# Rescheduling of the second layer norm, the normalised-input transposes, the score chunks and the DVE tail work in a software-pipelined cross-attention plus MoE kernel

A Trainium2 kernel in raw Bass, reviewed for correctness before it was run.

## The reference

~~~python
import numpy as np
import jax
import jax.numpy as jnp
def _softmax(x, axis=-1):
    return jax.nn.softmax(x, axis=axis)
def _gelu(x):
    return jax.nn.gelu(x, approximate=True)
def _silu(x):
    return jax.nn.silu(x)
def _sigmoid(x):
    return jax.nn.sigmoid(x)
def _layernorm(x, axis=-1, eps=1e-05):
    m = jnp.mean(x, axis=axis, keepdims=True)
    v = jnp.var(x, axis=axis, keepdims=True)
    return (x - m) / jnp.sqrt(v + eps)
def _scatter_add(tgt, idx, src, axis=0):
    return tgt.at[idx].add(src)
def _segment_sum(src, seg, n):
    return jax.ops.segment_sum(src, seg, n)
kernel_name = 'mk_xattn_ffn_d1_seqx_r8_015368'
def setup_inputs(seed: int=0):
    np.random.seed(seed)
    _w = jnp.asarray
    def _rec_inputs():
        import jax
        import jax.numpy as jnp
        _rk = jax.random.key(seed)
        x = 7.22e-05 + 1 * jax.random.normal(jax.random.fold_in(_rk, 1), (16, 256, 128), jnp.float32)
        _lenS = 256 - jax.random.randint(jax.random.fold_in(_rk, 7), (16,), 0, max(1, 256 // 4) + 1, jnp.int32)
        _lenS2 = 64 - jax.random.randint(jax.random.fold_in(_rk, 8), (16,), 0, max(1, 64 // 4) + 1, jnp.int32)
        _ctx_768P = jax.random.normal(jax.random.fold_in(_rk, 11), (16, 16, 96), jnp.float32)
        _ctx_768c = jax.random.dirichlet(jax.random.fold_in(_rk, 511), 0.3 * jnp.ones((16,), jnp.float32), (16, 64))
        _ctx_768t = jnp.einsum('bsk,bkd->bsd', _ctx_768c, _ctx_768P)
        _ctx_768t = _ctx_768t * jax.lax.rsqrt(jnp.mean(jnp.square(_ctx_768t)) + 1e-12) * 0.953939
        ctx_768 = 2.09791e-05 + 1.00001 * (_ctx_768t + 0.3 * jax.random.normal(jax.random.fold_in(_rk, 611), (16, 64, 96), jnp.float32))
        return (x, ctx_768)
    x, ctx_768 = _rec_inputs()
    def _L0_xattn_setup():
        import jax, jax.numpy as jnp
        import numpy as np
        HEADS = 8
        DIM_HEAD = 64
        SCALE = DIM_HEAD ** (-0.5)
        key = jax.random.key(seed)
        ks = jax.random.split(key, 7)
        b, n, m = (4, 256, 128)
        qd, cd, inner = (128, 96, HEADS * DIM_HEAD)
        s = lambda fan_in: 1.0 / np.sqrt(fan_in)
        return {'x': jax.random.normal(ks[0], (b, n, qd), jnp.float32), 'context': jax.random.normal(ks[1], (b, m, cd), jnp.float32), 'Wq': jax.random.normal(ks[2], (qd, inner), jnp.float32) * s(qd), 'Wk': jax.random.normal(ks[3], (cd, inner), jnp.float32) * s(cd), 'Wv': jax.random.normal(ks[4], (cd, inner), jnp.float32) * s(cd), 'Wout': jax.random.normal(ks[5], (inner, qd), jnp.float32) * s(inner), 'bout': jax.random.normal(ks[6], (qd,), jnp.float32) * 0.01}
    _L0_xattn_all = _L0_xattn_setup()
    _L0_xattn_in = {k: v for k, v in _L0_xattn_all.items() if k in ('Wq', 'Wk', 'Wv', 'Wout', 'bout')}
    del _L0_xattn_all
    def _L0_ffn_setup():
        import jax, jax.numpy as jnp
        import numpy as np
        B, S, D = (2, 256, 128)
        M = 256
        E = 8
        TOP_K = 2
        key = jax.random.key(seed)
        ks = jax.random.split(key, 5)
        std = 0.02
        return {'residual': jax.random.normal(ks[0], (B, S, D), jnp.float32), 'W_router': jax.random.normal(ks[1], (D, E), jnp.float32) * std, 'W_gate': jax.random.normal(ks[2], (E, D, M), jnp.float32) * std, 'b_gate': jnp.zeros((E, M), jnp.float32), 'W_up': jax.random.normal(ks[3], (E, D, M), jnp.float32) * std, 'b_up': jnp.zeros((E, M), jnp.float32), 'W_out': jax.random.normal(ks[4], (E, M, D), jnp.float32) * std, 'b_out': jnp.zeros((E, D), jnp.float32)}
    _L0_ffn_all = _L0_ffn_setup()
    _L0_ffn_in = {k: v for k, v in _L0_ffn_all.items() if k in ('W_router', 'W_gate', 'b_gate', 'W_up', 'b_up', 'W_out', 'b_out')}
    del _L0_ffn_all
    return {'x': x, 'ctx_768': ctx_768, 'L0_xattn_Wq': _L0_xattn_in['Wq'], 'L0_xattn_Wk': _L0_xattn_in['Wk'], 'L0_xattn_Wv': _L0_xattn_in['Wv'], 'L0_xattn_Wout': _L0_xattn_in['Wout'], 'L0_xattn_bout': _L0_xattn_in['bout'], 'L0_ffn_W_router': _L0_ffn_in['W_router'], 'L0_ffn_W_gate': _L0_ffn_in['W_gate'], 'L0_ffn_b_gate': _L0_ffn_in['b_gate'], 'L0_ffn_W_up': _L0_ffn_in['W_up'], 'L0_ffn_b_up': _L0_ffn_in['b_up'], 'L0_ffn_W_out': _L0_ffn_in['W_out'], 'L0_ffn_b_out': _L0_ffn_in['b_out']}
def reference(x, ctx_768, L0_xattn_Wq, L0_xattn_Wk, L0_xattn_Wv, L0_xattn_Wout, L0_xattn_bout, L0_ffn_W_router, L0_ffn_W_gate, L0_ffn_b_gate, L0_ffn_W_up, L0_ffn_b_up, L0_ffn_W_out, L0_ffn_b_out):
    import jax
    import jax.numpy as jnp
    def _L0_xattn_ref(x, context, Wq, Wk, Wv, Wout, bout):
        import jax, jax.numpy as jnp
        import numpy as np
        HEADS = 8
        DIM_HEAD = 64
        SCALE = DIM_HEAD ** (-0.5)
        b, n, _ = x.shape
        m = context.shape[1]
        q = (x @ Wq).reshape(b, n, HEADS, DIM_HEAD)
        k = (context @ Wk).reshape(b, m, HEADS, DIM_HEAD)
        v = (context @ Wv).reshape(b, m, HEADS, DIM_HEAD)
        sim = jnp.einsum('bihd,bjhd->bhij', q, k) * SCALE
        attn = jax.nn.softmax(sim, axis=-1)
        out = jnp.einsum('bhij,bjhd->bihd', attn, v).reshape(b, n, HEADS * DIM_HEAD)
        return out @ Wout + bout
    def _L0_ffn_ref(residual, W_router, W_gate, b_gate, W_up, b_up, W_out, b_out):
        import jax, jax.numpy as jnp
        import numpy as np
        B, S, D = (2, 256, 128)
        M = 256
        E = 8
        TOP_K = 2
        router_logits = jnp.einsum('bsd,de->bse', residual, W_router)
        router_probs = jax.nn.softmax(router_logits, axis=-1)
        top_k_probs, top_k_idx = jax.lax.top_k(router_probs, TOP_K)
        top_k_probs = top_k_probs / (jnp.sum(top_k_probs, -1, keepdims=True) + 1e-08)
        one_hot = jax.nn.one_hot(top_k_idx, E, dtype=residual.dtype)
        expert_weights = jnp.einsum('bsk,bske->bse', top_k_probs, one_hot)
        gate = jax.nn.silu(jnp.einsum('bsd,edm->ebsm', residual, W_gate) + b_gate[:, None, None, :])
        up = jnp.einsum('bsd,edm->ebsm', residual, W_up) + b_up[:, None, None, :]
        hidden = gate * up
        expert_out = jnp.einsum('ebsm,emd->ebsd', hidden, W_out) + b_out[:, None, None, :]
        output = jnp.einsum('bse,ebsd->bsd', expert_weights, expert_out)
        return output
    x = x + _L0_xattn_ref(_layernorm(x, axis=-1), ctx_768, L0_xattn_Wq, L0_xattn_Wk, L0_xattn_Wv, L0_xattn_Wout, L0_xattn_bout)
    x = x + _L0_ffn_ref(_layernorm(x, axis=-1), L0_ffn_W_router, L0_ffn_W_gate, L0_ffn_b_gate, L0_ffn_W_up, L0_ffn_b_up, L0_ffn_W_out, L0_ffn_b_out)
    return x
_drawn_inputs = setup_inputs
def setup_inputs(seed=0):
    import zlib
    import numpy as np
    out = dict(_drawn_inputs(seed))
    spreads = {'L0_ffn_b_gate': (0.0, 0.8), 'L0_ffn_b_up': (0.0, 0.8), 'L0_ffn_b_out': (0.0, 0.56)}
    factors = {'L0_xattn_bout': 4.985, 'L0_ffn_W_gate': 8.0, 'L0_ffn_W_up': 8.0, 'L0_ffn_W_out': 8.0}
    for name, (base, spread) in spreads.items():
        noise = np.random.default_rng([zlib.crc32(name.encode()), seed]).standard_normal(out[name].shape)
        drawn = base * np.exp(spread * noise) if base else spread * noise
        out[name] = jnp.asarray(drawn.astype(out[name].dtype))
    for name, factor in factors.items():
        out[name] = (out[name] * factor).astype(out[name].dtype)
    return out
~~~

## The kernel before

This version passed the check below.

Parts that the change does not touch are left out, as marked.

~~~python
from contextlib import ExitStack
import concourse.bass as bass
from concourse import mybir
F32 = mybir.dt.float32
F32R = mybir.dt.float32r
U32 = mybir.dt.uint32
ALU = mybir.AluOpType
ACT = mybir.ActivationFunctionType
AX_X = mybir.AxisListType.X
P = 128
EPS = 1e-5
NORM_EPS = 1e-8
def xattn_moe_kernel(nc, x, ctx_in, Wq, Wk, Wv, Wout, bout, Wr, Wg, bg, Wu, bu, Wo, bo, out):
    NB, SEQ, D = x.shape
    _, J, CD = ctx_in.shape
    INNER = Wq.shape[1]
    DH = 64
    H = INNER // DH
    HP = H // 2
    E, _, M = Wg.shape
    MC = M // P
    TOK = 512
    KT = TOK // P
    BT = TOK // SEQ
    NT = NB * SEQ // TOK
    CH = E * MC
    HB = H // 2
    SCALE = DH ** -0.5
    LAG = 3
    WB_PARTS = ((0, 2), (2, 6), (6, 8))
    NHB = 4
    PAIR = 2 * BT * J
# ... lines 33 to 35 left out
    ctxT_dram = [nc.dram_tensor(f"ctxT_{n}_scratch", (CD, (NT + 1) * BT * J), F32, kind="Internal").ap() for n in ("hi", "lo")]
    w_dram = nc.dram_tensor("expert_weights_scratch", (E, TOK), F32, kind="Internal").ap()
    with ExitStack() as stack:
        def sb(name, shape, dt=F32):
            return stack.enter_context(nc.sbuf_tensor(name, shape, dt))
        def sem(name):
            return stack.enter_context(nc.semaphore(name))
# ... lines 43 to 127 left out
        def bank(name):
            return stack.enter_context(nc.psum_tensor(name, [P, 512], F32))
# ... lines 130 to 148 left out
        S = {n: sem(n) for n in names}
        def wait(eng, name, value):
            if not isinstance(value, int) or value > 0:
                eng.wait_ge(S[name], value)
# ... lines 153 to 156 left out
        def walk(eng, step):
# ... lines 158 to 163 left out
            with eng.Fori(0, NT // 2 - 1) as pair:
                T = pair * 2
# ... lines 166 to 183 left out
        def _(sp):
            sp.dma_start(x_raw[:, 0, :, :], x_t[0]).then_inc(S["x_loaded"], 16)
            sp.dma_start(probs[:, 0, :, :].rearrange("p h j -> p (h j)"), Wq).then_inc(S["attn_w_loaded"], 16)
            sp.dma_start(probs[0:CD, 1, :, :].rearrange("p h j -> p (h j)"), Wk).then_inc(S["attn_w_loaded"], 16)
            sp.dma_start(x1[:, :, :, :].rearrange("p a k d -> p (a k d)")[:, 0:8 * CD].rearrange("p (s c) -> p s c", c=CD),
                         ctx_in.rearrange("b j c -> (b j) c").rearrange("(s p) c -> p s c", p=P)
                         ).then_inc(S["ctx_loaded"], 16)
            sp.dma_start(probs[0:CD, 2, :, :].rearrange("p h j -> p (h j)"), Wv).then_inc(S["attn_w_loaded"], 16)
            sp.dma_start(probs[:, 3, :, :].rearrange("p h j -> p (h j)").rearrange("p (s d) -> p s d", d=D),
                         Wout.rearrange("(s p) d -> p s d", p=P)).then_inc(S["attn_w_loaded"], 16)
# ... lines 194 to 213 left out
            sp.dma_start(as_f32(ctxc_lo[:, :]), ctxT_dram[1][:, 0:PAIR]).then_inc(S["ctxc_loaded"], 16)
            sp.dma_start(x_raw[:, 1, :, :], x_t[1]).then_inc(S["x_loaded"], 16)
            def step(T, c, odd):
                y_of, main, early = T - 1, T + 1, T + 2
                def index(t):
                    return t if isinstance(t, int) else sp.snap(t)
                if c == 4 and live(y_of):
                    at = index(y_of)
                    sp.wait_ge(S["y_added"], y_of + 1)
                    sp.dma_start(out_t[at], y_out[:, :, :]).then_inc(S["y_stored"], 16)
                if c == 7 and live(main) and live(T + 3):
                    at = index(ahead(T + 3))
                    sp.wait_ge(S["x1_ready"], main * 2 + 2)
                    sp.dma_start(x_raw[:, 1 - odd, :, :], x_t[at]).then_inc(S["x_loaded"], 16)
                if c in (8, 10) and live(early):
                    q = (c - 8) // 2
                    sp.wait_ge(S["b_lo_done"], early * 2 + q + 1)
                    wait(sp, "ot_ready", early * 2)
                    for b in range(BT):
                        for par in range(2):
# ... lines 234 to 244 left out
                if c == 14 and live(main):
# ... lines 246 to 250 left out
                    for n, (e0, e1) in enumerate(WB_PARTS):
                        if e1 == E:
                            wait(sp, "gw_done", T * CH + CH)
                        sp.dma_start(wb[:, e0:e1, :], w_dram[e0:e1, :].partition_broadcast(P)
                                     ).then_inc(S[f"wb_loaded{n}"], 16)
            walk(sp, step)
            sp.wait_ge(S["y_stored"], NT * 16)
            sp.wait_ge(S["x_loaded"], (NT + 1) * 16)
            sp.wait_ge(S["ctxc_loaded"], (NT // 2 + 1) * 32)
        @block.tensor
        def _(pe):
# ... lines 262 to 288 left out
            pe.wait_ge(S["small_loaded"], 64)
            nc.tensor.transpose(T_ps[:, 0:2 * CH], bgu_raw[:, :], ident[0:2 * CH, 0:2 * CH]).then_inc(S["bgu_T"], 1)
            pe.wait_ge(S["prep_T_read"], 3)
            wqT = y_out[:, :, :].rearrange("p k d -> p (k d)")
# ... lines 293 to 331 left out
            def attn_out(b):
                w = slice(b * SEQ, (b + 1) * SEQ)
                for q in range(HP):
                    last = mm3(O_ps[:, w], b_hi[:, b, q, :], b_lo[:, b, q, :], pT_hi[:, q, w], pT_lo[:, q, w],
                               start=(q == 0), stop=(q == HP - 1))
                last.then_inc(S["ot_ready"], 1)
            def step(T, c, odd):
                y_of, main, early = T - 1, T + 1, T + 2
                if live(T):
                    n = T * CH + c
                    rhs_h, rhs_l = xn2T_hi[:, odd, :], xn2T_lo[:, odd, :]
                    if c == 0:
                        pe.wait_ge(S["x2T_lo"], T * 2 + 2)
                    if c == 0 and isinstance(T, int) and T == 0:
                        pe.wait_ge(S["w_lo_ready"], 3)
                        pe.wait_ge(S["w_hi_ready"], 3)
                    wait(pe, "gate_done", n - 1)
                    mm3(gate_ps[c % 2][:, :], wg_hi[:, c, :], wg_lo[:, c, :], rhs_h, rhs_l).then_inc(S["gate_ready"], 1)
                    wait(pe, "h_done", n - 1)
                    mm3(up_ps[c % 2][:, :], wu_hi[:, c, :], wu_lo[:, c, :], rhs_h, rhs_l).then_inc(S["up_ready"], 1)
                t, d = (T, c - LAG) if c >= LAG else (T - 1, c - LAG + CH)
                if live(t):
                    if d == 0:
                        wait(pe, "y_read", t)
                        pe.wait_ge(S["wT_done"], t + 1)
                        if isinstance(t, int) and t == 0:
# ... lines 358 to 362 left out
                if live(early):
                    if c in (5, 6) and not odd:
                        if c == 5:
                            pe.wait_ge(S["ctxc_loaded"], early * 16 + 32)
                            wait(pe, "ot_read", main * 2 + 2)
                            wait(pe, "s_sub", early * KT)
                        else:
                            pe.wait_ge(S["a_lo_done"], early * 2 + 2)
                        a_piece(early, 2 * (c - 5), O_ps)
                        a_piece(early, 2 * (c - 5) + 1, S_ps)
                    if c == 6:
                        pe.wait_ge(S["xn_ready"], early + 1)
                        wait(pe, "x1_ready", main * 2 + 2)
                        for k in range(KT):
                            last = nc.tensor.transpose(T_ps[:, k * P:(k + 1) * P], xn[:, k, :], ident[:, :])
                        last.then_inc(S["xT_ready"], 1)
                    if 7 <= c < 7 + KT:
                        k = c - 7
                        if k == 0:
                            pe.wait_ge(S["xT_lo"], early + 1)
                            pe.wait_ge(S["a_lo_done"], early * 2 + 4 if not odd else early * 2 + 2)
                        else:
                            pe.wait_ge(S["s_sub"], early * KT + k)
                        scores(early, odd, k)
                    if c in (8, 10):
                        q = (c - 8) // 2
                        if q == 0:
                            wait(pe, "ot_read", main * 2 + 2)
                        else:
                            pe.wait_ge(S["b_lo_done"], early * 2 + 1)
                        b_piece(odd, q)
                if c < 2 and live(main):
                    pe.wait_ge(S["pT_lo_done"], main * KT + c + 2)
# ... lines 396 to 405 left out
                if c == 3 and live(y_of):
# ... lines 407 to 409 left out
                    for k in range(KT):
                        last = nc.tensor.transpose(T_ps[:, k * P:(k + 1) * P], yT_sb[:, k * P:(k + 1) * P], ident[:, :])
                    last.then_inc(S["yT_ready"], 1)
                if live(main):
                    if c in (4, 5):
# ... lines 415 to 418 left out
                        if b == 1:
                            pe.wait_ge(S["x1_ready"], main * 2 + 1)
                        for k in (2 * b, 2 * b + 1):
                            last = nc.tensor.transpose(T_ps[:, k * P:(k + 1) * P], ot_sb[:, k * P:(k + 1) * P],
                                                       ident[:, :])
                        last.then_inc(S["ott_ready"], 1)
                    if c in (7, 9):
                        b = (c - 7) // 2
                        if b == 0 and live(early):
                            pe.wait_ge(S["xT_lo"], early + 1)
                        if b == 1:
                            pe.wait_ge(S["x2T_lo"], main * 2 + 1)
                        pe.wait_ge(S["xn2_ready"], main * 2 + b + 1)
                        for k in (2 * b, 2 * b + 1):
                            last = nc.tensor.transpose(T_ps[:, k * P:(k + 1) * P], xn2[:, k, :], ident[:, :])
                        last.then_inc(S["x2T_ready"], 1)
                    if c == 11:
                        pe.wait_ge(S["x2T_lo"], main * 2 + 2)
                        if live(early):
                            pe.wait_ge(S["b_lo_done"], early * 2 + 2)
                        if isinstance(main, int) and main == 0:
                            pe.wait_ge(S["wr_ready"], 1)
                        for k in range(KT):
                            w = slice(k * P, k * P + P)
                            o = O_ps[:, 2 * E * k:2 * E * (k + 1)]
                            nc.tensor.matmul(o, xn2T_hi[:, 1 - odd, w], wr_hl[:, :, :].rearrange("p a e -> p (a e)"),
                                             start=True, stop=False)
                            last = nc.tensor.matmul(o[:, 0:E], xn2T_lo[:, 1 - odd, w], wr_hl[:, 0, :],
                                                    start=False, stop=True)
                        last.then_inc(S["router_ready"], 1)
# ... lines 449 to 461 left out
        def _(act):
            copy = nc.scalar.copy
            act.wait_ge(S["prep_T"], 1)
            copy(y_out[:, :, :].rearrange("p k d -> p (k d)"), gate_ps[0][:, :]).then_inc(S["prep_T_read"], 1)
            act.wait_ge(S["prep_T"], 2)
            copy(ot_sb[:, 0:HP * CD], gate_ps[1][:, 0:HP * CD]).then_inc(S["prep_T_read"], 1)
            act.wait_ge(S["prep_T"], 3)
            copy(yT_sb[:, 0:HP * CD], up_ps[0][:, 0:HP * CD]).then_inc(S["prep_T_read"], 1)
            for n in range(2):
                act.wait_ge(S["prep_ctx_T"], n + 1)
                copy(ctxT_hi[:, n * 512:(n + 1) * 512], (up_ps[1], y_ps)[n][0:CD, :]).then_inc(S["prep_ctx_hi"], 1)
            act.wait_ge(S["bgu_T"], 1)
            copy(bgu[:, :, :].rearrange("p a c -> p (a c)"), T_ps[:, 0:2 * CH]).then_inc(S["bgu_ready"], 1)
            for n in range(4):
                act.wait_ge(S["prep_fold"], n + 1)
                dst = (m_hi, m_hi, n_hi, n_hi)[n][:, :, :].rearrange("p (q r) d -> p r q d", r=2)[:, n % 2, :, :]
                nc.scalar.mul(dst, folded(n),
                              SCALE if n < 2 else 1.0).then_inc(S["prep_fold_hi"], 1)
            act.wait_ge(S["small_loaded"], 64)
            copy(wr_hl[:, 0, :], wr_raw[:, :]).then_inc(S["wr_hi_ready"], 1)
            act.wait_ge(S["bo_loaded"], 48)
            copy(bo_hi[:, :], bo_raw[:, :]).then_inc(S["bo_hi_ready"], 1)
            def step(T, c, odd):
                y_of, main, early = T - 1, T + 1, T + 2
                if c == 3 and live(y_of):
                    act.wait_ge(S["down_done"], y_of * CH + CH)
                    copy(yT_sb[:, :], y_ps[:, :]).then_inc(S["y_read"], 1)
                if live(T):
                    n = T * CH + c
                    act.wait_ge(S["gate_ready"], n + 1)
                    wait(act, "gw_done", n - 1)
                    nc.scalar.activation(gate_sb(c), gate_ps[c % 2][:, :], ACT.Silu, bias=bgu[:, 0, c:c + 1]
                                         ).then_inc(S["gate_done"], 1)
                t, d = (T, c - 1) if c >= 1 else (T - 1, CH - 1)
                if live(t):
                    act.wait_ge(S["h_done"], t * CH + d + 1)
                    wait(act, "down_done", t * CH + d - NHB + 1)
                    copy(h_hi[:, d % NHB, :], h_sb(d)).then_inc(S["h_hi_done"], 1)
                if isinstance(T, int) and T == -1 and 2 <= c < 5:
                    if c == 2:
                        act.wait_ge(S["ffn_w_loaded"], 48)
                    w, src = ((wg_hi, wb[:, 0:4, :]), (wu_hi, wb[:, 4:8, :]), (wo_hi, ffn_tmp[:, 0:4, :]))[c - 2]
                    copy(w[:, :, :].rearrange("p c n -> p (c n)"), src.rearrange("p a n -> p (a n)")
                         ).then_inc(S["w_hi_ready"], 1)
                if live(early):
                    if c == 6:
                        act.wait_ge(S["ln1_rstd"], early + 1)
                        act.wait_ge(S["x_loaded"], early * 16 + 16)
                        for k in range(KT):
                            last = nc.scalar.activation(xn[:, k, :], x_raw[:, odd, k, :], ACT.Identity,
                                                        bias=nmr[:, k:k + 1], scale=rstd[:, k:k + 1])
                        last.then_inc(S["xn_ready"], 1)
                    if c in (5, 6) and not odd:
                        for i in range(2):
                            q = 2 * (c - 5) + i
                            act.wait_ge(S["a_ready"], early * 2 + q + 1)
                            copy(a_hi[:, :, 2 * q:2 * q + 2, :].rearrange("p b h j -> p h b j"),
                                 (O_ps, S_ps)[i][:, :].rearrange("p (h b j) -> p h b j", h=2, j=J)
                                 ).then_inc(S["a_hi_done"], 1)
                    if c == 6:
                        act.wait_ge(S["xT_ready"], early + 1)
                        copy(xnT_hi[:, :], T_ps[:, :]).then_inc(S["xT_hi"], 1)
                    if c in (8, 10):
                        q = (c - 8) // 2
                        act.wait_ge(S["b_ready"], early * 2 + q + 1)
                        wait(act, "b_moved", early * 256)
                        copy(bs_hi[:, 4 * q:4 * q + 4, :].rearrange("p h d -> p (h d)"), O_ps[:, :]
                             ).then_inc(S["b_hi_done"], 1)
                if live(main):
                    if c == 12:
                        act.wait_ge(S["logits_ready"], main + 1)
                        nc.scalar.activation(lg_e[:, :, :], lg_d[:, :, :], ACT.Exp).then_inc(S["route_exp"], 1)
                if live(early):
                    if c == 12:
                        act.wait_ge(S["s_sub"], early * KT + KT)
                        for i in range(2):
                            last = nc.scalar.activation(probs[:, 2 * i:2 * i + 2, :, :], probs[:, 2 * i:2 * i + 2, :, :],
                                                        ACT.Exp)
                            last.then_inc(S["exp_done"], 1)
                for a, k, on in ((early, c - 14, c >= 14), (main, c + 2, c < 2)):
                    if on and live(a):
                        act.wait_ge(S["pT_ready"], a * KT + k + 1)
                        copy(pT_hi[:, :, k * P:(k + 1) * P], T_ps[:, :].rearrange("p (q n) -> p q n", q=HP)
                             ).then_inc(S["pT_hi_done"], 1)
                if live(main):
                    if c in (2, 4):
                        b = (c - 2) // 2
                        act.wait_ge(S["ot_ready"], main * 2 + b + 1)
                        nc.scalar.activation(ot_sb[:, b * SEQ:(b + 1) * SEQ], O_ps[:, b * SEQ:(b + 1) * SEQ], ACT.Identity,
                                             bias=bout_col[:, 0:1]).then_inc(S["ot_read"], 1)
                    if c in (7, 8):
                        b = c - 7
                        act.wait_ge(S["ln2_rstd"], main * 2 + b + 1)
                        for k in (2 * b, 2 * b + 1):
                            last = nc.scalar.activation(xn2[:, k, :], x1[:, 1 - odd, k, :], ACT.Identity,
                                                        bias=nmr[:, KT + k:KT + k + 1], scale=rstd[:, KT + k:KT + k + 1])
                        last.then_inc(S["xn2_ready"], 1)
                    if c in (7, 9):
                        b = (c - 7) // 2
                        w = slice(b * SEQ, (b + 1) * SEQ)
                        act.wait_ge(S["x2T_ready"], main * 2 + b + 1)
                        copy(xn2T_hi[:, 1 - odd, w], T_ps[:, w]).then_inc(S["x2T_hi"], 1)
            walk(act, step)
        @block.gpsimd
        def _(pool):
            nc.gpsimd.memset(ident[:, :], 0.0).then_inc(S["ident_ready"], 1)
            pool.wait_ge(S["ident_ready"], 1)
            nc.gpsimd.affine_select(out=ident[:, :], in_=ident[:, :], compare_op=ALU.not_equal, fill=1.0, base=0,
                                    pattern=[[-1, P]], channel_multiplier=1).then_inc(S["ident_ready"], 1)
            nc.gpsimd.memset(m_half[:, :], -0.5).then_inc(S["half_ready"], 1)
            nc.gpsimd.iota(iota_e[:, :, :], [[0, KT], [1, E]], base=0, channel_multiplier=0,
                           allow_small_or_imprecise_dtypes=True).then_inc(S["iota_ready"], 1)
            pool.wait_ge(S["small_loaded"], 64)
            pool.wait_ge(S["half_ready"], 1)
            def step(T, c, odd):
                main, early = T + 1, T + 2
                if live(T):
                    n = T * CH + c
                    for part, (e0, _) in enumerate(WB_PARTS):
                        if c == e0 * MC:
                            pool.wait_ge(S[f"wb_loaded{part}"], T * 16 + 16)
                    pool.wait_ge(S["gate_done"], n + 1)
                    wait(pool, "h_done", n - 1)
                    nc.gpsimd.tensor_tensor(gw_sb(c), gate_sb(c), wb[:, c // MC, :], ALU.mult).then_inc(S["gw_done"], 1)
                if live(early):
                    if c == 5:
                        pool.wait_ge(S["ln1_stats"], early * 4 + 4)
                        nc.gpsimd.tensor_tensor(rstd[:, 0:KT], var_eps[:, 0:KT], m_half[:, 0:KT], ALU.pow
                                                ).then_inc(S["ln1_pow"], 1)
                        pool.wait_ge(S["ln1_pow"], early + 1)
                        nc.gpsimd.tensor_tensor(nmr[:, 0:KT], neg_mean[:, 0:KT], rstd[:, 0:KT], ALU.mult
                                                ).then_inc(S["ln1_rstd"], 1)
                    if c in (13, 14, 15):
                        norm(early, c - 13)
                if live(main):
                    if c == 0:
                        norm(main, 3)
                    if c in (5, 6):
                        b = c - 5
                        w = slice(KT + 2 * b, KT + 2 * b + 2)
                        pool.wait_ge(S["ln2_stats"], main * 8 + 4 * b + 4)
                        nc.gpsimd.tensor_tensor(rstd[:, w], var_eps[:, w], m_half[:, w], ALU.pow
                                                ).then_inc(S["ln2_pow"], 1)
                        pool.wait_ge(S["ln2_pow"], main * 2 + b + 1)
                        nc.gpsimd.tensor_tensor(nmr[:, w], neg_mean[:, w], rstd[:, w], ALU.mult
                                                ).then_inc(S["ln2_rstd"], 1)
            def norm(a, k):
                pool.wait_ge(S["inv_done"], a * 2 + k // 2 + 1)
                nc.gpsimd.tensor_tensor(probs[:, k, :, :], probs[:, k, :, :],
                                        r_inv[:, k, :].unsqueeze(2).to_broadcast([P, H, J]), ALU.mult
                                        ).then_inc(S["norm_done"], 1)
            walk(pool, step)
        @block.vector
        def _(dve):
            V = nc.vector
# ... lines 617 to 632 left out
            dve.wait_ge(S["bgu_ready"], 1)
            def stats(src, col, ks, base, name):
                for k in ks:
                    last = V.bn_stats(bn[:, col + k, :], src(k))
# ... lines 637 to 639 left out
                V.tensor_tensor(m_diff[:, w], bn[:, w, 1], bn[:, w, 4], ALU.subtract)
                V.tensor_tensor(v_sum[:, w], bn[:, w, 2], bn[:, w, 5], ALU.add).then_inc(S[name], 1)
                dve.wait_ge(S[name], base + 2)
                V.scalar_tensor_tensor(m_sq[:, w], m_diff[:, w], 0.25, m_diff[:, w], ALU.mult, ALU.mult)
# ... lines 644 to 646 left out
                dve.wait_ge(S[name], base + 3)
                V.tensor_tensor(var_eps[:, w], v_eps[:, w], m_sq[:, w], ALU.add).then_inc(S[name], 1)
            def split_lo(lo, full, hi):
                return V.tensor_tensor(lo, full, as_f32(hi), ALU.subtract)
            ROUTE = 8
            def step(T, c, odd):
# ... lines 653 to 664 left out
                if c == 4 and live(y_of):
                    dve.wait_ge(S["yT_ready"], y_of + 1)
                    V.tensor_tensor(y_out[:, :, :].rearrange("p k d -> p (k d)"), T_ps[:, :],
                                    x1[:, 1 - odd, :, :].rearrange("p k d -> p (k d)"), ALU.add).then_inc(S["y_added"], 1)
                if live(main):
                    if c in (5, 6):
                        b = c - 5
                        dve.wait_ge(S["ott_ready"], main * 2 + b + 1)
                        dve.wait_ge(S["x_loaded"], main * 16 + 16)
                        V.tensor_tensor(x1[:, 1 - odd, 2 * b:2 * b + 2, :],
                                        T_ps[:, b * SEQ:(b + 1) * SEQ].rearrange("p (k d) -> p k d", d=D),
                                        x_raw[:, 1 - odd, 2 * b:2 * b + 2, :], ALU.add).then_inc(S["x1_ready"], 1)
                        dve.wait_ge(S["x1_ready"], main * 2 + b + 1)
                        stats(lambda k: x1[:, 1 - odd, k, :], KT, (2 * b, 2 * b + 1), main * 8 + 4 * b, "ln2_stats")
                if live(early):
                    if c == 5:
                        dve.wait_ge(S["x_loaded"], early * 16 + 16)
                        wait(dve, "ln1_rstd", early)
                        stats(lambda k: x_raw[:, odd, k, :], 0, (0, 1, 2, 3), early * 4, "ln1_stats")
                    if c == 7:
                        dve.wait_ge(S["xT_hi"], early + 1)
                        split_lo(xnT_lo[:, :], T_ps[:, :], xnT_hi[:, :]).then_inc(S["xT_lo"], 1)
                    if c in (6, 7) and not odd:
                        for i in range(2):
                            q = 2 * (c - 6) + i
                            dve.wait_ge(S["a_hi_done"], early * 2 + q + 1)
                            w = (slice(None), slice(None), slice(2 * q, 2 * q + 2), slice(None))
                            split_lo(a_lo[w].rearrange("p b h j -> p h b j"),
                                     (O_ps, S_ps)[i][:, :].rearrange("p (h b j) -> p h b j", h=2, j=J),
                                     a_hi[w].rearrange("p b h j -> p h b j")).then_inc(S["a_lo_done"], 1)
                    if 8 <= c < 8 + KT:
                        k = c - 8
                        s3 = S_ps[:, :].rearrange("p (h j) -> p h j", h=H)
                        dve.wait_ge(S["s_ready"], early * KT + k + 1)
                        V.tensor_reduce(s_max[:, k, :], s3, AX_X, ALU.max).then_inc(S["s_maxed"], 1)
                        dve.wait_ge(S["s_maxed"], early * KT + k + 1)
                        V.tensor_tensor(probs[:, k, :, :], s3, s_max[:, k, :].unsqueeze(2).to_broadcast([P, H, J]),
                                        ALU.subtract).then_inc(S["s_sub"], 1)
                if live(main) and c in (8, 10):
                    b = (c - 8) // 2
                    w = slice(b * SEQ, (b + 1) * SEQ)
                    dve.wait_ge(S["x2T_hi"], main * 2 + b + 1)
                    split_lo(xn2T_lo[:, 1 - odd, w], T_ps[:, w], xn2T_hi[:, 1 - odd, w]).then_inc(S["x2T_lo"], 1)
                if live(early) and c in (9, 11):
                    q = (c - 9) // 2
                    dve.wait_ge(S["b_hi_done"], early * 2 + q + 1)
                    w = slice(4 * q, 4 * q + 4)
                    split_lo(bs_lo[:, w, :].rearrange("p h d -> p (h d)"), O_ps[:, :],
                             bs_hi[:, w, :].rearrange("p h d -> p (h d)")).then_inc(S["b_lo_done"], 1)
                if live(main) and c == 12:
                    at = main * ROUTE
                    o = O_ps[:, 0:KT * 2 * E].rearrange("p (k a e) -> p k a e", k=KT, a=2)
                    dve.wait_ge(S["router_ready"], main + 1)
                    V.tensor_copy(lg_lo[:, :, :], o[:, :, 1, :]).then_inc(S["route_step"], 1)
                    dve.wait_ge(S["route_step"], at + 1)
                    V.tensor_tensor(lg[:, :, :], o[:, :, 0, :], lg_lo[:, :, :], ALU.add).then_inc(S["route_step"], 1)
                    dve.wait_ge(S["route_step"], at + 2)
                    V.tensor_copy(lg_lo[:, :, :], lg[:, :, :])
                    for k in range(KT):
                        last = V.max(top[:, k, :], lg[:, k, :])
                    last.then_inc(S["route_step"], 1)
                    dve.wait_ge(S["route_step"], at + 3)
                    V.tensor_tensor(lg_d[:, :, :], lg[:, :, :], top[:, :, 0:1].to_broadcast([P, KT, E]), ALU.subtract
                                    ).then_inc(S["logits_ready"], 1)
                    for k in range(KT):
                        last = V.max_index(top_at[:, k, :], top[:, k, :], lg[:, k, :])
                    last.then_inc(S["route_step"], 1)
                    dve.wait_ge(S["route_step"], at + 4)
                    V.tensor_tensor(oh1[:, :, :], iota_e[:, :, :], top_at[:, :, 0:1].to_broadcast([P, KT, E]),
                                    ALU.is_equal)
                    V.tensor_tensor(oh2[:, :, :], iota_e[:, :, :], top_at[:, :, 1:2].to_broadcast([P, KT, E]),
                                    ALU.is_equal).then_inc(S["route_step"], 1)
                    dve.wait_ge(S["route_step"], at + 5)
                    V.tensor_tensor(sel[:, :, :], oh1[:, :, :], oh2[:, :, :], ALU.add).then_inc(S["route_step"], 1)
                if live(main) and c == 13:
                    at = main * ROUTE
                    dve.wait_ge(S["route_exp"], main + 1)
                    dve.wait_ge(S["route_step"], at + 6)
                    V.tensor_tensor(sel_e[:, :, :], sel[:, :, :], lg_e[:, :, :], ALU.mult)
                    V.tensor_reduce(den_a[:, :], lg_e[:, :, :], AX_X, ALU.add).then_inc(S["route_step"], 1)
                    dve.wait_ge(S["route_step"], at + 7)
                    V.tensor_reduce(den_b[:, :], sel_e[:, :, :], AX_X, ALU.add).then_inc(S["route_step"], 1)
                    dve.wait_ge(S["route_step"], at + 8)
                    V.scalar_tensor_tensor(den[:, :], den_a[:, :], NORM_EPS, den_b[:, :], ALU.mult, ALU.add
                                           ).then_inc(S["w_steps"], 1)
                    dve.wait_ge(S["w_steps"], main * 3 + 1)
                    V.reciprocal(den_inv[:, :], den[:, :]).then_inc(S["w_steps"], 1)
                    dve.wait_ge(S["w_steps"], main * 3 + 2)
                    V.tensor_tensor(wst[:, :, 3 * E:4 * E], sel_e[:, :, :],
                                    den_inv[:, :].unsqueeze(2).to_broadcast([P, KT, E]), ALU.mult)
                    V.tensor_tensor(wst[:, :, 0:E].bitcast(F32R), sel_e[:, :, :],
                                    den_inv[:, :].unsqueeze(2).to_broadcast([P, KT, E]), ALU.mult)
                    V.tensor_tensor(wst[:, :, 2 * E:3 * E].bitcast(F32R), sel_e[:, :, :],
                                    den_inv[:, :].unsqueeze(2).to_broadcast([P, KT, E]), ALU.mult
                                    ).then_inc(S["w_steps"], 1)
                    dve.wait_ge(S["w_steps"], main * 3 + 3)
                    V.tensor_tensor(wst[:, :, E:2 * E], wst[:, :, 3 * E:4 * E], wst[:, :, 0:E], ALU.subtract
                                    ).then_inc(S["w_ready"], 1)
                if live(early) and c in (13, 14):
                    i = c - 13
                    w = slice(2 * i, 2 * i + 2)
                    dve.wait_ge(S["exp_done"], early * 2 + i + 1)
                    V.tensor_reduce(r_sum[:, w, :], probs[:, w, :, :], AX_X, ALU.add).then_inc(S["sums_done"], 1)
                    dve.wait_ge(S["sums_done"], early * 2 + i + 1)
                    V.reciprocal(r_inv[:, w, :], r_sum[:, w, :]).then_inc(S["inv_done"], 1)
                if live(y_of) and c == 14:
                    dve.wait_ge(S["y_stored"], y_of * 16 + 16)
                if live(main) and c == 14:
                    dve.wait_ge(S["wT_ready"], main + 1)
                    wait(dve, "w_saved", main * 16)
                    V.tensor_copy(wT[:, :], T_ps[0:4 * E, :])
                    V.tensor_copy(wT_r[:, :], T_ps[0:4 * E, :]).then_inc(S["wT_done"], 1)
                t, d = (T, c - 1) if c >= 1 else (T - 1, c - 1 + CH)
                if live(t):
                    dve.wait_ge(S["gw_done"], t * CH + d + 1)
                    dve.wait_ge(S["up_ready"], t * CH + d + 1)
                    wait(dve, "h_lo_done", t * CH + d - 1)
                    V.scalar_tensor_tensor(h_sb(d), up_ps[d % 2][:, :], bgu[:, 1, d:d + 1], gw_sb(d), ALU.add, ALU.mult
                                           ).then_inc(S["h_done"], 1)
                t, d = (T, c - 2) if c >= 2 else (T - 1, c - 2 + CH)
                if live(t):
                    dve.wait_ge(S["h_hi_done"], t * CH + d + 1)
                    split_lo(h_lo[:, d % NHB, :], h_sb(d), h_hi[:, d % NHB, :]).then_inc(S["h_lo_done"], 1)
            walk(dve, step)
_INS = ['x', 'ctx_768', 'L0_xattn_Wq', 'L0_xattn_Wk', 'L0_xattn_Wv', 'L0_xattn_Wout', 'L0_xattn_bout',
        'L0_ffn_W_router', 'L0_ffn_W_gate', 'L0_ffn_b_gate', 'L0_ffn_W_up', 'L0_ffn_b_up', 'L0_ffn_W_out',
        'L0_ffn_b_out']
_OUTS = [((16, 256, 128), 'float32')]
def kernel(**inputs):
    import numpy as _np
# ... lines 795 to 799 left out
    for name in _INS:
        a = _np.ascontiguousarray(inputs[name])
        arrays[f"in_{name}_dram"] = a
        args.append(nc.dram_tensor(f"in_{name}_dram", a.shape, _mybir.dt.from_np(a.dtype), kind="ExternalInput").ap())
    for i, (shape, dtype) in enumerate(_OUTS):
        dt = _mybir.dt.from_np(_np.dtype(dtype))
        args.append(nc.dram_tensor(f"out_{i}_dram", shape, dt, kind="ExternalOutput").ap())
# ... lines 807 to 811 left out
~~~

## The change

The change handles the second layer norm one tile at a time instead of in two halves: one statistics pass, one rstd/bias step on GpSimd, four transposes into `T_ps`, one hi copy and one lo split. To make room, the first-norm transpose and the four score chunks each start one chunk later. On the vector engine, work that nothing needs at once (statistics, expert one-hots, softmax sums) moves behind the FFN chunk's `h` and `h_lo`, so the expert pipeline is fed earlier. Semaphore targets for the second norm change from two events per tile to one.

~~~diff
--- before.py
+++ after.py
@@ -340,9 +340,9 @@
                 if live(T):
                     n = T * CH + c
                     rhs_h, rhs_l = xn2T_hi[:, odd, :], xn2T_lo[:, odd, :]
                     if c == 0:
-                        pe.wait_ge(S["x2T_lo"], T * 2 + 2)
+                        pe.wait_ge(S["x2T_lo"], T + 1)
                     if c == 0 and isinstance(T, int) and T == 0:
                         pe.wait_ge(S["w_lo_ready"], 3)
                         pe.wait_ge(S["w_hi_ready"], 3)
                     wait(pe, "gate_done", n - 1)
@@ -369,16 +369,16 @@
                         else:
                             pe.wait_ge(S["a_lo_done"], early * 2 + 2)
                         a_piece(early, 2 * (c - 5), O_ps)
                         a_piece(early, 2 * (c - 5) + 1, S_ps)
-                    if c == 6:
+                    if c == 7:
                         pe.wait_ge(S["xn_ready"], early + 1)
                         wait(pe, "x1_ready", main * 2 + 2)
                         for k in range(KT):
                             last = nc.tensor.transpose(T_ps[:, k * P:(k + 1) * P], xn[:, k, :], ident[:, :])
                         last.then_inc(S["xT_ready"], 1)
-                    if 7 <= c < 7 + KT:
-                        k = c - 7
+                    if 8 <= c < 8 + KT:
+                        k = c - 8
                         if k == 0:
                             pe.wait_ge(S["xT_lo"], early + 1)
                             pe.wait_ge(S["a_lo_done"], early * 2 + 4 if not odd else early * 2 + 2)
                         else:
@@ -421,20 +421,17 @@
                         for k in (2 * b, 2 * b + 1):
                             last = nc.tensor.transpose(T_ps[:, k * P:(k + 1) * P], ot_sb[:, k * P:(k + 1) * P],
                                                        ident[:, :])
                         last.then_inc(S["ott_ready"], 1)
-                    if c in (7, 9):
-                        b = (c - 7) // 2
-                        if b == 0 and live(early):
+                    if c == 8:
+                        if live(early):
                             pe.wait_ge(S["xT_lo"], early + 1)
-                        if b == 1:
-                            pe.wait_ge(S["x2T_lo"], main * 2 + 1)
-                        pe.wait_ge(S["xn2_ready"], main * 2 + b + 1)
-                        for k in (2 * b, 2 * b + 1):
+                        pe.wait_ge(S["xn2_ready"], main + 1)
+                        for k in range(KT):
                             last = nc.tensor.transpose(T_ps[:, k * P:(k + 1) * P], xn2[:, k, :], ident[:, :])
                         last.then_inc(S["x2T_ready"], 1)
                     if c == 11:
-                        pe.wait_ge(S["x2T_lo"], main * 2 + 2)
+                        pe.wait_ge(S["x2T_lo"], main + 1)
                         if live(early):
                             pe.wait_ge(S["b_lo_done"], early * 2 + 2)
                         if isinstance(main, int) and main == 0:
                             pe.wait_ge(S["wr_ready"], 1)
@@ -502,8 +499,14 @@
                         act.wait_ge(S["ffn_w_loaded"], 48)
                     w, src = ((wg_hi, wb[:, 0:4, :]), (wu_hi, wb[:, 4:8, :]), (wo_hi, ffn_tmp[:, 0:4, :]))[c - 2]
                     copy(w[:, :, :].rearrange("p c n -> p (c n)"), src.rearrange("p a n -> p (a n)")
                          ).then_inc(S["w_hi_ready"], 1)
+                if live(main) and c == 7:
+                    act.wait_ge(S["ln2_rstd"], main + 1)
+                    for k in range(KT):
+                        last = nc.scalar.activation(xn2[:, k, :], x1[:, 1 - odd, k, :], ACT.Identity,
+                                                    bias=nmr[:, KT + k:KT + k + 1], scale=rstd[:, KT + k:KT + k + 1])
+                    last.then_inc(S["xn2_ready"], 1)
                 if live(early):
                     if c == 6:
                         act.wait_ge(S["ln1_rstd"], early + 1)
                         act.wait_ge(S["x_loaded"], early * 16 + 16)
@@ -517,9 +520,9 @@
                             act.wait_ge(S["a_ready"], early * 2 + q + 1)
                             copy(a_hi[:, :, 2 * q:2 * q + 2, :].rearrange("p b h j -> p h b j"),
                                  (O_ps, S_ps)[i][:, :].rearrange("p (h b j) -> p h b j", h=2, j=J)
                                  ).then_inc(S["a_hi_done"], 1)
-                    if c == 6:
+                    if c == 7:
                         act.wait_ge(S["xT_ready"], early + 1)
                         copy(xnT_hi[:, :], T_ps[:, :]).then_inc(S["xT_hi"], 1)
                     if c in (8, 10):
                         q = (c - 8) // 2
@@ -548,20 +551,11 @@
                         b = (c - 2) // 2
                         act.wait_ge(S["ot_ready"], main * 2 + b + 1)
                         nc.scalar.activation(ot_sb[:, b * SEQ:(b + 1) * SEQ], O_ps[:, b * SEQ:(b + 1) * SEQ], ACT.Identity,
                                              bias=bout_col[:, 0:1]).then_inc(S["ot_read"], 1)
-                    if c in (7, 8):
-                        b = c - 7
-                        act.wait_ge(S["ln2_rstd"], main * 2 + b + 1)
-                        for k in (2 * b, 2 * b + 1):
-                            last = nc.scalar.activation(xn2[:, k, :], x1[:, 1 - odd, k, :], ACT.Identity,
-                                                        bias=nmr[:, KT + k:KT + k + 1], scale=rstd[:, KT + k:KT + k + 1])
-                        last.then_inc(S["xn2_ready"], 1)
-                    if c in (7, 9):
-                        b = (c - 7) // 2
-                        w = slice(b * SEQ, (b + 1) * SEQ)
-                        act.wait_ge(S["x2T_ready"], main * 2 + b + 1)
-                        copy(xn2T_hi[:, 1 - odd, w], T_ps[:, w]).then_inc(S["x2T_hi"], 1)
+                    if c == 8:
+                        act.wait_ge(S["x2T_ready"], main + 1)
+                        copy(xn2T_hi[:, 1 - odd, :], T_ps[:, :]).then_inc(S["x2T_hi"], 1)
             walk(act, step)
         @block.gpsimd
         def _(pool):
             nc.gpsimd.memset(ident[:, :], 0.0).then_inc(S["ident_ready"], 1)
@@ -595,15 +589,14 @@
                         norm(early, c - 13)
                 if live(main):
                     if c == 0:
                         norm(main, 3)
-                    if c in (5, 6):
-                        b = c - 5
-                        w = slice(KT + 2 * b, KT + 2 * b + 2)
-                        pool.wait_ge(S["ln2_stats"], main * 8 + 4 * b + 4)
+                    if c == 6:
+                        w = slice(KT, 2 * KT)
+                        pool.wait_ge(S["ln2_stats"], main * 4 + 4)
                         nc.gpsimd.tensor_tensor(rstd[:, w], var_eps[:, w], m_half[:, w], ALU.pow
                                                 ).then_inc(S["ln2_pow"], 1)
-                        pool.wait_ge(S["ln2_pow"], main * 2 + b + 1)
+                        pool.wait_ge(S["ln2_pow"], main + 1)
                         nc.gpsimd.tensor_tensor(nmr[:, w], neg_mean[:, w], rstd[:, w], ALU.mult
                                                 ).then_inc(S["ln2_rstd"], 1)
             def norm(a, k):
                 pool.wait_ge(S["inv_done"], a * 2 + k // 2 + 1)
@@ -673,16 +666,10 @@
                         dve.wait_ge(S["x_loaded"], main * 16 + 16)
                         V.tensor_tensor(x1[:, 1 - odd, 2 * b:2 * b + 2, :],
                                         T_ps[:, b * SEQ:(b + 1) * SEQ].rearrange("p (k d) -> p k d", d=D),
                                         x_raw[:, 1 - odd, 2 * b:2 * b + 2, :], ALU.add).then_inc(S["x1_ready"], 1)
-                        dve.wait_ge(S["x1_ready"], main * 2 + b + 1)
-                        stats(lambda k: x1[:, 1 - odd, k, :], KT, (2 * b, 2 * b + 1), main * 8 + 4 * b, "ln2_stats")
                 if live(early):
-                    if c == 5:
-                        dve.wait_ge(S["x_loaded"], early * 16 + 16)
-                        wait(dve, "ln1_rstd", early)
-                        stats(lambda k: x_raw[:, odd, k, :], 0, (0, 1, 2, 3), early * 4, "ln1_stats")
-                    if c == 7:
+                    if c == 8:
                         dve.wait_ge(S["xT_hi"], early + 1)
                         split_lo(xnT_lo[:, :], T_ps[:, :], xnT_hi[:, :]).then_inc(S["xT_lo"], 1)
                     if c in (6, 7) and not odd:
                         for i in range(2):
@@ -691,21 +678,19 @@
                             w = (slice(None), slice(None), slice(2 * q, 2 * q + 2), slice(None))
                             split_lo(a_lo[w].rearrange("p b h j -> p h b j"),
                                      (O_ps, S_ps)[i][:, :].rearrange("p (h b j) -> p h b j", h=2, j=J),
                                      a_hi[w].rearrange("p b h j -> p h b j")).then_inc(S["a_lo_done"], 1)
-                    if 8 <= c < 8 + KT:
-                        k = c - 8
+                    if 9 <= c < 9 + KT:
+                        k = c - 9
                         s3 = S_ps[:, :].rearrange("p (h j) -> p h j", h=H)
                         dve.wait_ge(S["s_ready"], early * KT + k + 1)
                         V.tensor_reduce(s_max[:, k, :], s3, AX_X, ALU.max).then_inc(S["s_maxed"], 1)
                         dve.wait_ge(S["s_maxed"], early * KT + k + 1)
                         V.tensor_tensor(probs[:, k, :, :], s3, s_max[:, k, :].unsqueeze(2).to_broadcast([P, H, J]),
                                         ALU.subtract).then_inc(S["s_sub"], 1)
-                if live(main) and c in (8, 10):
-                    b = (c - 8) // 2
-                    w = slice(b * SEQ, (b + 1) * SEQ)
-                    dve.wait_ge(S["x2T_hi"], main * 2 + b + 1)
-                    split_lo(xn2T_lo[:, 1 - odd, w], T_ps[:, w], xn2T_hi[:, 1 - odd, w]).then_inc(S["x2T_lo"], 1)
+                if live(main) and c == 9:
+                    dve.wait_ge(S["x2T_hi"], main + 1)
+                    split_lo(xn2T_lo[:, 1 - odd, :], T_ps[:, :], xn2T_hi[:, 1 - odd, :]).then_inc(S["x2T_lo"], 1)
                 if live(early) and c in (9, 11):
                     q = (c - 9) // 2
                     dve.wait_ge(S["b_hi_done"], early * 2 + q + 1)
                     w = slice(4 * q, 4 * q + 4)
@@ -725,18 +710,8 @@
                     last.then_inc(S["route_step"], 1)
                     dve.wait_ge(S["route_step"], at + 3)
                     V.tensor_tensor(lg_d[:, :, :], lg[:, :, :], top[:, :, 0:1].to_broadcast([P, KT, E]), ALU.subtract
                                     ).then_inc(S["logits_ready"], 1)
-                    for k in range(KT):
-                        last = V.max_index(top_at[:, k, :], top[:, k, :], lg[:, k, :])
-                    last.then_inc(S["route_step"], 1)
-                    dve.wait_ge(S["route_step"], at + 4)
-                    V.tensor_tensor(oh1[:, :, :], iota_e[:, :, :], top_at[:, :, 0:1].to_broadcast([P, KT, E]),
-                                    ALU.is_equal)
-                    V.tensor_tensor(oh2[:, :, :], iota_e[:, :, :], top_at[:, :, 1:2].to_broadcast([P, KT, E]),
-                                    ALU.is_equal).then_inc(S["route_step"], 1)
-                    dve.wait_ge(S["route_step"], at + 5)
-                    V.tensor_tensor(sel[:, :, :], oh1[:, :, :], oh2[:, :, :], ALU.add).then_inc(S["route_step"], 1)
                 if live(main) and c == 13:
                     at = main * ROUTE
                     dve.wait_ge(S["route_exp"], main + 1)
                     dve.wait_ge(S["route_step"], at + 6)
@@ -759,15 +734,8 @@
                                     ).then_inc(S["w_steps"], 1)
                     dve.wait_ge(S["w_steps"], main * 3 + 3)
                     V.tensor_tensor(wst[:, :, E:2 * E], wst[:, :, 3 * E:4 * E], wst[:, :, 0:E], ALU.subtract
                                     ).then_inc(S["w_ready"], 1)
-                if live(early) and c in (13, 14):
-                    i = c - 13
-                    w = slice(2 * i, 2 * i + 2)
-                    dve.wait_ge(S["exp_done"], early * 2 + i + 1)
-                    V.tensor_reduce(r_sum[:, w, :], probs[:, w, :, :], AX_X, ALU.add).then_inc(S["sums_done"], 1)
-                    dve.wait_ge(S["sums_done"], early * 2 + i + 1)
-                    V.reciprocal(r_inv[:, w, :], r_sum[:, w, :]).then_inc(S["inv_done"], 1)
                 if live(y_of) and c == 14:
                     dve.wait_ge(S["y_stored"], y_of * 16 + 16)
                 if live(main) and c == 14:
                     dve.wait_ge(S["wT_ready"], main + 1)
@@ -784,8 +752,34 @@
                 t, d = (T, c - 2) if c >= 2 else (T - 1, c - 2 + CH)
                 if live(t):
                     dve.wait_ge(S["h_hi_done"], t * CH + d + 1)
                     split_lo(h_lo[:, d % NHB, :], h_sb(d), h_hi[:, d % NHB, :]).then_inc(S["h_lo_done"], 1)
+                if live(early) and c == 5:
+                    dve.wait_ge(S["x_loaded"], early * 16 + 16)
+                    wait(dve, "ln1_rstd", early)
+                    stats(lambda k: x_raw[:, odd, k, :], 0, range(KT), early * 4, "ln1_stats")
+                if live(main) and c == 6:
+                    dve.wait_ge(S["x1_ready"], main * 2 + 2)
+                    stats(lambda k: x1[:, 1 - odd, k, :], KT, range(KT), main * 4, "ln2_stats")
+                if live(main) and c == 12:
+                    at = main * ROUTE
+                    for k in range(KT):
+                        last = V.max_index(top_at[:, k, :], top[:, k, :], lg[:, k, :])
+                    last.then_inc(S["route_step"], 1)
+                    dve.wait_ge(S["route_step"], at + 4)
+                    V.tensor_tensor(oh1[:, :, :], iota_e[:, :, :], top_at[:, :, 0:1].to_broadcast([P, KT, E]),
+                                    ALU.is_equal)
+                    V.tensor_tensor(oh2[:, :, :], iota_e[:, :, :], top_at[:, :, 1:2].to_broadcast([P, KT, E]),
+                                    ALU.is_equal).then_inc(S["route_step"], 1)
+                    dve.wait_ge(S["route_step"], at + 5)
+                    V.tensor_tensor(sel[:, :, :], oh1[:, :, :], oh2[:, :, :], ALU.add).then_inc(S["route_step"], 1)
+                if live(early) and c in (13, 14):
+                    i = c - 13
+                    w = slice(2 * i, 2 * i + 2)
+                    dve.wait_ge(S["exp_done"], early * 2 + i + 1)
+                    V.tensor_reduce(r_sum[:, w, :], probs[:, w, :, :], AX_X, ALU.add).then_inc(S["sums_done"], 1)
+                    dve.wait_ge(S["sums_done"], early * 2 + i + 1)
+                    V.reciprocal(r_inv[:, w, :], r_sum[:, w, :]).then_inc(S["inv_done"], 1)
             walk(dve, step)
 _INS = ['x', 'ctx_768', 'L0_xattn_Wq', 'L0_xattn_Wk', 'L0_xattn_Wv', 'L0_xattn_Wout', 'L0_xattn_bout',
         'L0_ffn_W_router', 'L0_ffn_W_gate', 'L0_ffn_b_gate', 'L0_ffn_W_up', 'L0_ffn_b_up', 'L0_ffn_W_out',
         'L0_ffn_b_out']
~~~

## The check

The check is the build for the chip, then a run in the instruction-level simulator with its race detector on. The run must end, and the outputs must be finite and agree with the reference within bounds. The ways it can end:

A. it passes
B. a data race: two accesses to the same memory (SBUF, PSUM or DRAM) that nothing orders, a PSUM bank conflict among them
C. a semaphore race: a wait that different increments can meet, or an increment or clear that is not ordered with a wait and can change what the wait sees
D. deadlock or hang: instructions wait on each other for ever, whether the build finds the cycle, the simulator stops, or the run times out
E. NaN or inf turns up in an output or on the way
F. wrong values: finite, but they differ from the reference by more than the check allows
G. a read of memory that was never written or still holds another tile's data, or an access out of bounds
H. the build refuses the kernel: no space, an operand or instruction that the hardware rules do not allow, or a check of the builder such as low-precision accumulation
I. the chip stops the program with an error

## The review, before the run

Constants: NT=8, KT=4, CH=16. A step T works on early=T+2, main=T+1 and y_of=T-1.

**Counts**
- `ln2_stats`: one `stats` call gives 4 increments (base+1 to base+4). The base is `main * 4` and Pool waits for `main * 4 + 4`. Consistent.
- `ln2_pow`, `ln2_rstd`, `xn2_ready`, `x2T_ready`, `x2T_hi`, `x2T_lo`: one increment per tile. Every visible wait is `main + 1`, or `T + 1` at c==0, where tile T was main one step earlier. No visible wait still uses `main * 2`.
- `x1_ready` is still 2 per tile, and its waits stay at `main * 2 + 1` and `main * 2 + 2`.
- `route_step` is still 8 per tile: three in the first part of c=12, three in the moved block, two at c=13. The wait for `at + 6` at c=13 follows the moved block.

**T_ps, the riskiest bank**
- c=4,5: attention output; DVE reads it into x1.
- c=7: xT waits `x1_ready` for `main * 2 + 2`, so both reads are over. ACT copies at c=7 and DVE splits at c=8 after `xT_hi`.
- c=8: x2T waits `xT_lo` for `early + 1`, which follows both readers. At T=6 early is not live, and `xn2_ready` then implies ln2 statistics and both x1 adds.
- ACT reads x2T at c=8; DVE reads at c=9 after `x2T_hi`. PE waits for `x2T_lo` at c=11, before the later transposes reuse the bank.

**O_ps and S_ps**
- The k=0 score waits for `a_lo_done` and stands before `b_piece` in the c==8 code, so neither bank is overwritten under the a splits.
- Scores run at c=8..11 and `s_sub` at c=9..12. Each next score waits for `early * KT + k`. The next tile's a pieces wait for `early * KT`.

**Deadlock trace**
- c=5: DVE needs `gw_done` of chunk 4 before its late ln1 statistics. Pool issues gw of chunk 5 before it waits for `ln1_stats`. No cycle.
- c=6: DVE needs gw of chunk 5, a_hi from ACT c=5 and the ott half from PE c=5. Pool's ln2 wait comes after gw of chunk 6.
- c=7: ACT now waits `ln2_rstd` before `xT_ready`. The producer is Pool c=6, which needs DVE c=6 and nothing later from ACT.
- c=8: PE needs `xT_lo`, first in DVE c=8, which needs ACT c=7.
- c=11 and 12: score k=3 needs DVE c=11. The router needs `b_lo_done`, also DVE c=11. DVE c=12 does `s_sub` k=3 and `logits_ready` before h, so ACT's exps can proceed.
- c=13 and 14: Pool issues gw before `norm`. `inv_done` arrives by the end of the same DVE step, whose h needs, of Pool's work, only the preceding chunk's gw. Closed.

**Reuse in flight**
- xn2 is rewritten after ACT waited for the preceding tile's `x2T_ready`.
- var_eps and neg_mean for ln2 are rewritten after a chain through `x2T_hi`, `xn2_ready` and `ln2_rstd`.
- x_raw reload waits `x1_ready` of main. DVE's ln1 wait on `x_loaded` still precedes the second x1 add, so reload increments cannot stand in for an older load.
- DVE reads x1 for statistics after waiting for `main * 2 + 2`, which covers both of its own writes.
- xn2T slot `1 - odd` was last read by step T-1's matmuls, earlier in PE order than the x2T transposes that ACT waits for.

**Shapes and numerics**
- `range(KT)` should serve the column slice as the four-element tuple did. The full-width copy and split are [128, 512] on both sides. The arithmetic is unchanged.

**Least trusted place**
ACT now writes xn2 at c=7 before it waits for PE to finish reading xn. That needs the two to be separate buffers, and their allocation is not shown. They carry separate names. An unseen wait with an old `main * 2` target would hang; the visible router wait leaves no need for one.

Chances: A 88%, B 4%, C 1%, D 4%, E 0.5%, F 1%, G 0.5%, H 0.7%, I 0.3%.

Forecast: A.

## The result

The version passed the check.

## Which parts matter

Each of these was run through the same check:

- the change without its part at lines 379 to 436 (from `if 7 <= c < 7 + KT:`) of the kernel before: deadlocked ("DeadlockException: Deadlock detected! / simulate(): machine quiescent with 36 timeline(s) still parked — deadlock: /   core 0 I-109: parked on SemWait { wait: SyncWait { sync_type: semaphore, id: 140, ant_name: Some("b_lo_done"), wait_mode: sem_ge_imm, wait_value: Some(4), wait_reg: None }, receive_overhead_ns: 0 }")
- the change without its part at lines 552 to 684 (from `if c in (7, 8):`) of the kernel before: failed with a data race ("RaceCondition: Single-core race (core 0) / READ(bn) without proper synchronization with prior op WRITE(bn) which is DVE instruction #19, but this READ is only synchronized with DVE instructions through #17. / Prior Instruction I-3001 : DVE BNStats wait:S[x_loaded]>=16 out=[dt.float32@bn_set:[[48, 128], [1, 6]]] in=[dt.float32@x_raw_set:[[1024, 128], [1, 128]]] ")
- the change without its part at lines 729 to 788 (from `for k in range(KT):`) of the kernel before: deadlocked ("DeadlockException: Deadlock detected! / simulate(): machine quiescent with 37 timeline(s) still parked — deadlock: /   core 0 I-1794: parked on SemWait { wait: SyncWait { sync_type: semaphore, id: 130, ant_name: Some("ln1_rstd"), wait_mode: sem_ge_imm, wait_value: Some(1), wait_reg: None }, receive_overhead_ns: 4 }")

## Why

The change passed whole. Three runs with one part left out decide how far its pieces depend on each other.

**One event per tile for the second norm.** ACT gives one `xn2_ready` per tile at c==7. PE waits with `pe.wait_ge(S["xn2_ready"], main + 1)`, and `x2T_ready`, `x2T_hi` and `x2T_lo` follow the same count.

The first run kept PE's old lines (scores at `7 <= c < 7 + KT`, transposes in two halves, old targets) against the new producers. It deadlocked, and the one printed waiter needs `b_lo_done` >= 4. By SP's `early * 2 + q + 1`, that is early=1, q=1, so main=0.

In code order for T=-1, PE reaches c==9 and its second half wants `xn2_ready` >= main * 2 + 2 = 2. Tile 0 gives one. The next comes from ACT in the following step. Before that, ACT must pass c==10, where it waits for the `b_piece` that PE issues at c==10, behind its own c==9 wait. PE's wait holds up ACT, and ACT's wait needs PE. `b_lo_done` then stops short, which matches the printed waiter. That PE is the root is inferred, since only one of 36 timelines is printed.

**Moved statistics need both removal and insertion.** The third run left out DVE's tail blocks while the old statistics calls were already gone; the old `max_index` and softmax-sum blocks stayed in place. Pool at c==5 waits for `ln1_stats` >= 4, which nothing raises. Its `ln1_rstd` increment lies behind that wait. ACT at c==6 waits for `ln1_rstd` >= 1, the printed value with early=0.

The second run had the reverse: old statistics calls kept, tail calls added, with the old second-norm lines of ACT and Pool kept as well. The detector reported a READ of `bn` ordered only through DVE #17, while the BNStats write was #19. The printed `S[x_loaded]>=16` fits early=0. The likely reading is that the second ln1 call uses the same `early * 4` base, so the first call's increments already meet its inner waits. The first of those waits stands in lines left out above. In the passing version there is one call per norm and tile, so base+1 to base+4 belong to that call alone.

**T_ps.** Its users at c=7 to 9 are ordered by lines:
- xT at c==7 waits `wait(pe, "x1_ready", main * 2 + 2)`, after both DVE adds.
- x2T at c==8 waits `xT_lo` >= early + 1, which DVE raises after `xT_hi`, so both readers are done.
- When early is not live, `xn2_ready` stands in: it follows `ln2_rstd`, then `ln2_stats`, then `dve.wait_ge(S["x1_ready"], main * 2 + 2)`.
- DVE's split waits `x2T_hi`, and PE's c==11 waits `x2T_lo` >= main + 1.

Dropping the `xT_lo` wait from the x2T block alone would leave the one in the k==0 score, earlier in PE order at the same c. Not run.

**Late DVE work.** Pool issues each chunk's `gw` before it waits for `ln1_stats`, `ln2_stats` or `inv_done`. Of Pool's work, DVE's `h` at c needs only `gw` of chunk c-1. So these Pool waits do not keep DVE from passing `h` and reaching the tail. Putting Pool's norm work ahead of `gw` within the same c would still let DVE's `h` proceed on the earlier chunk by this count. Not run.

**Not settled.** No run isolates the shift of xT from c==6 to c==7, the new place of ACT's xn2 block, the late `max_index` or the late softmax sums. The storage of `xn` and `xn2` is in lines left out; apart from their separate names, the pass of the check is the only evidence on it.

## On a chip

A simulator pass leaves open whether the reordering saves any time, since nothing shown measures it. On the chip, an ordering of `T_ps`, `O_ps` or `S_ps` that failed would matter: the Trainium skill page "PSUM — Partial Sum Buffer" says two engines on the same bank and quadrant at once raise an error and can corrupt data. That these accesses are ordered rests on the code's waits; no chip run is shown.

## The review in hindsight

The forecast of A was right. The step that decided it was the count of every second-norm semaphore: "one increment per tile. Every visible wait is `main + 1`, or `T + 1` at c==0". The first run with a part left out bears this out, since old `main * 2` targets against new producers deadlock. The review also foresaw that outcome when it wrote that an unseen wait with an old `main * 2` target would hang.

The T_ps chain and the step-by-step trace of DVE against Pool match the code. Counting `ln2_stats` as "one `stats` call gives 4 increments" touched the property that the second run broke, where two calls most likely shared one base.

One real gap: the deadlock trace skips c=9 and c=10. At c=9 DVE now waits for `x2T_hi` ahead of the `b_lo_done` split, so ACT's c==8 copy stands in that path. It closes, because PE issues both `b_piece` and the x2T transposes at c==8 and ACT copies both at c==8, but the review did not write it down. The place it trusted least, the storage of `xn` and `xn2`, was not isolated by any run.

## What to carry to other kernels

When a producer goes from two events per tile to one, change every wait on it in the same edit. Here old targets left in PE gave a deadlock whose printed waiter named a different semaphore, so trace back from the printed wait in code order. When a block is moved within one engine's stream, check that it exists exactly once: zero copies starved `ln1_rstd`, and with two copies of the statistics a read of `bn` lost its ordering against a DVE write.
